# Trunk block: test-time-training scan, gated MLPs, expert layer and latent attention

A Trainium2 kernel in Tile, and a series of changes to it. Each change is traced through the code, then its result is given.

The first part runs a serial scan of 32 steps (`NM`), four to each of eight chunks: every step forms a layer-norm gradient on the vector and scalar engines and accumulates weights in the PSUM tile `wacc`. Most of the rest of that part (gated MLP, `finish` of the chunk before, projections of the next chunk) is one chain of Python generators, and `fill` traces pieces of it until their yielded times cover the running budget. `done` holds back `prepare` until the next chunk's keys, rows and queries are traced, and tags such as `zb`, `pn_sq` and `hid` own one slot each. After it come an expert layer over four position classes and a latent attention with a full softmax, whose results reach HBM through `y`. Tile dependencies order the engines, and the trace order fixes the order in which tiles of one tag take their slots.

## The inputs

The reference program's inputs, by name, type and shape:

~~~text
L0_attn_hidden_states: float32 [4, 512, 512]
L0_attn_position_ids: int32 [4, 512]
L0_attn_q_w: float32 [512, 512]
L0_attn_k_w: float32 [512, 512]
L0_attn_v_w: float32 [512, 512]
L0_attn_o_w: float32 [512, 512]
L0_attn_W1: float32 [32, 16, 16]
L0_attn_b1: float32 [32, 1, 16]
L0_attn_ttt_norm_weight: float32 [32, 16]
L0_attn_ttt_norm_bias: float32 [32, 16]
L0_attn_ttt_lr_weight: float32 [32, 1, 512]
L0_attn_ttt_lr_bias: float32 [32, 1]
L0_attn_learnable_token_idx: float32 [16]
L0_attn_post_norm_weight: float32 [512]
L0_attn_post_norm_bias: float32 [512]
L0_ffn_gate_w: float32 [1408, 512]
L0_ffn_up_w: float32 [1408, 512]
L0_ffn_down_w: float32 [512, 1408]
L0_ffn_gate_s: float32 [1408]
L0_ffn_up_s: float32 [1408]
L0_ffn_down_s: float32 [512]
L1_attn_W_DKV: float32 [512, 128]
L1_attn_b_DKV: float32 [128]
L1_attn_W_UK: float32 [128, 2048]
L1_attn_b_UK: float32 [2048]
L1_attn_W_UV: float32 [128, 2048]
L1_attn_b_UV: float32 [2048]
L1_attn_W_DQ: float32 [512, 384]
L1_attn_b_DQ: float32 [384]
L1_attn_W_UQ: float32 [384, 2048]
L1_attn_b_UQ: float32 [2048]
L1_attn_W_QR: float32 [128, 64]
L1_attn_W_KR: float32 [128, 64]
L1_attn_W_O: float32 [2048, 512]
L1_attn_b_O: float32 [512]
L1_ffn_gate_up_proj: float32 [4, 512, 1024]
L1_ffn_down_proj: float32 [4, 512, 512]
~~~

## The kernel

This version passes the check below. Parts that the changes do not touch are left out, as marked.

~~~python
import math
from contextlib import ExitStack
from itertools import chain
import numpy as np
import concourse.bass as bass
import concourse.tile as tile
from concourse import mybir
from concourse.masks import make_identity
from concourse._compat import with_exitstack
F32 = mybir.dt.float32
AF = mybir.ActivationFunctionType
ALU = mybir.AluOpType
AX = mybir.AxisListType
PSUM = bass.MemoryType.PSUM
P = 128
B, L, HS = 4, 512, 512
NT = B * L
NC = HS // P
NH, HD, K = 32, 16, 16
NM = L // K
NG = 16
W2 = NG * HD
CH = 4
CT = CH * K
NCHUNK = NM // CH
CW = B * CT
NS = 8
RW = 2 * 64 + 4
START = 20.0
GAPS, LAST_GAPS = (11.0, 4.0, 8.0), (8.0, 2.0, 3.0)
TTT_EPS = 1e-6
LN_EPS = 1e-5
INTER = 1408
NI = INTER // P
H, D, KVC, QC, RD = 16, 128, 128, 384, 64
HALF = RD // 2
THETA = 10000.0
NHG = 4
HPG = H // NHG
KQ = P - HALF
E, EI = 4, 512
@with_exitstack
def trunk_kernel(ctx: ExitStack, tc: tile.TileContext, a: dict, out: bass.AP):
    nc = tc.nc
    const = ctx.enter_context(tc.tile_pool(name="const", bufs=1))
    def load(pool, name, shape, src=None, eng=None):
        t = pool.tile(shape, F32, tag=name, name=name)
        (eng or nc.sync).dma_start(out=t, in_=a[name] if src is None else src)
        return t
    ident = const.tile([P, P], F32, tag="ident", name="ident")
    make_identity(nc, ident)
    eps_ln = const.tile([P, 1], F32, tag="eps_ln", name="eps_ln")
    nc.vector.memset(eps_ln, LN_EPS)
    dram = ctx.enter_context(tc.tile_pool(name="dram", bufs=1, space=bass.MemoryType.DRAM))
    yd = dram.tile([B, L, HS], F32, tag="yd", name="yd")
    xe_d = dram.tile([2 * NCHUNK, P, NC, E, 32], F32, tag="xe_d", name="xe_d")
    bo = const.tile([P, HS], F32, tag="bo", name="bo")
    eps_ttt = const.tile([P, 1], F32, tag="eps_ttt", name="eps_ttt")
    nc.vector.memset(eps_ttt, TTT_EPS)
    def rows_of(ap, b):
        return ap[b].rearrange("(j e) d -> j e d", e=E)
    with ExitStack() as px:
        one = px.enter_context(tc.tile_pool(name="b_one", bufs=1))
        wk = px.enter_context(tc.tile_pool(name="b_wk", bufs=2))
        ps_pj = px.enter_context(tc.tile_pool(name="b_pspj", bufs=2, space=PSUM))
        ps_ff = px.enter_context(tc.tile_pool(name="b_psff", bufs=2, space=PSUM))
        ps_dn = px.enter_context(tc.tile_pool(name="b_psdn", bufs=1, space=PSUM))
        ps_st = px.enter_context(tc.tile_pool(name="b_psst", bufs=1, space=PSUM))
        quarters = [slice(32 * q, 32 * q + 32) for q in range(4)]
        def mm(out, lhsT, rhs, start=True, stop=True):
            nc.tensor.matmul(out, lhsT=lhsT, rhs=rhs, start=start, stop=stop, skip_group_check=True)
        def psum():
            return ps_pj.tile([P, 512], F32, tag="pj", name="pj")
        xTs, xns = {}, {}
        def load_rows(t, src, ch, u):
            for b2 in range(2):
                nc.sync.dma_start(
                    out=t[b2 * CT : (b2 + 1) * CT, :], in_=src[2 * u + b2, ch * CT : (ch + 1) * CT, :]
                )
        def row_norm(dst, src, nm):
            st = wk.tile([P, 6], F32, tag="ln_st", name=f"ln_st{nm}")
            mv = wk.tile([P, 2], F32, tag="ln_mv", name=f"ln_mv{nm}")
            nc.vector.bn_stats(out=st, in_=src)
            nc.vector.bn_aggr(out=mv, in_=st)
            rs = wk.tile([P, 1], F32, tag="ln_rs", name=f"ln_rs{nm}")
            nc.scalar.activation(rs, mv[:, 1:2], AF.Sqrt, bias=eps_ln, scale=1.0)
            nc.vector.reciprocal(rs, rs)
            nc.vector.tensor_scalar(dst, src, mv[:, 0:1], rs, ALU.subtract, ALU.mult)
        def transposed(src):
            pt = psum().rearrange("p (c t) -> p c t", c=NC)
            for c in range(NC):
                nc.tensor.transpose(pt[:, c, :], src[:, c * P : (c + 1) * P], ident)
            return pt
        def norm_rows(ch):
            for u in range(2):
                xt = wk.tile([P, HS], F32, tag="xt", name=f"xt{ch}_{u}", bufs=4)
                load_rows(xt, a["x"], ch, u)
                row_norm(xt, xt, f"{ch}_{u}")
                xns[ch, u] = xt
        def norm_turn(ch):
            xTs[ch] = wk.tile([P, NC, CW], F32, tag="xT", name=f"xT{ch}", bufs=3)
            for u in range(2):
                nc.scalar.copy(xTs[ch][:, :, u * P : (u + 1) * P], transposed(xns.pop((ch, u))))
                yield 0.6
        norm_rows(0)
        wk_w = load(one, "wk", [P, NC, HS], a["wk"].rearrange("(c p) o -> p c o", p=P))
        wv_w = load(one, "wv", [P, NC, HS], a["wv"].rearrange("(c p) o -> p c o", p=P))
        def by_head(name):
            return a[name].rearrange("(al r) (be bp h d) -> al r be bp h d", al=4, be=4, bp=2, h=2)[:, 0, :, 0]
        row = {nm: wk.tile([P, HS], F32, tag="yf", name=f"row_{nm}", bufs=4)[:1] for nm in ("gamma", "beta", "dsc", "small")}
# ... lines 111 to 120 left out
        gamma_row = wk.tile([P, HS], F32, tag="xr", name="gamma_row")
        gbeta_row = one.tile([P, HS], F32, tag="gbeta_row", name="gbeta_row")
        lrw = load(one, "lrw", [P, NC, P], a["lrw"].rearrange("(c p) m -> p c m", p=P))
        wq_w = load(one, "wq", [P, NC, HS], a["wq"].rearrange("(c p) o -> p c o", p=P))
        one_row = one.tile([1, P], F32, tag="one_row", name="one_row")
        nc.vector.memset(one_row, 1.0)
        def spread_row(dst, src):
            pr = psum()[:, : src.shape[-1]]
            mm(pr, one_row, src)
            nc.vector.tensor_copy(dst, pr)
        spread_row(gamma_row, row["gamma"])
        spread_row(gbeta_row, row["beta"])
        lrb = one.tile([P, P + K], F32, tag="lrb", name="lrb")
        spread_row(lrb, rows_small)
        tok = lrb[:, P:]
        sel8 = one.tile([NS, P], F32, tag="sel8", name="sel8")
        tok8 = one.tile([NS, 2, 4, HD], F32, tag="tok8", name="tok8")
# ... lines 138 to 144 left out
        w0 = one.tile([P, NC, HD], F32, tag="w0", name="w0")
# ... lines 146 to 152 left out
        by_tok = one.tile([P, 2, 4, HD], F32, tag="by_tok", name="by_tok")
# ... lines 154 to 156 left out
        lrb_s = one.tile([P, NS, 4], F32, tag="lrb_s", name="lrb_s")
# ... lines 158 to 160 left out
        rows_d = [dram.tile([CH, NS, K, B, RW], F32, tag=f"rows{ch}", name=f"rows{ch}") for ch in range(NCHUNK)]
        z_d = [dram.tile([NC * P, B, CT], F32, tag=f"z{ch}", name=f"z{ch}") for ch in range(NCHUNK)]
        k1, q1, rows = {}, {}, {}
        def features(ch, w, got, tag, bufs):
            t = got[ch] = wk.tile([P, NC, CW], F32, tag=tag, name=f"{tag}_{ch}", bufs=bufs)
            for be in range(NC):
                pp = psum()[:, :CW]
                for c in range(NC):
                    mm(pp, w[:, c, be * P : (be + 1) * P], xTs[ch][:, c, :], c == 0, c == NC - 1)
                nc.scalar.copy(t[:, be, :], pp)
                yield 1.72
        def keys(ch):
            return features(ch, wk_w, k1, "k1", 2)
        def queries(ch):
            return features(ch, wq_w, q1, "q1", 3)
        def token_tile(ch, u):
            t = wk.tile([P, NS, RW], F32, tag="rows", name=f"rows_{ch}_{u}")
            view = t.rearrange("p (be h) x -> p be h x", h=2)
            tcols = slice(u * P, (u + 1) * P)
            def split(ap):
                return ap.rearrange("p (be al h d) -> p be al h d", be=NC, al=4, h=2)
            pk = psum()
            for be in range(NC):
                nc.tensor.transpose(pk[:, be * P : (be + 1) * P], k1[ch][:, be, tcols], ident)
            for h in range(2):
                nc.scalar.copy(
                    view[:, :, h, 0:64].rearrange("p be (al d) -> p be al d", d=HD), split(pk)[:, :, :, h, :]
                )
            yield 0.6
            pv = psum()
            for c in range(NC):
                mm(pv, xTs[ch][:, c, tcols], wv_w[:, c, :], c == 0, c == NC - 1)
            for h in range(2):
                nc.vector.tensor_add(
                    view[:, :, h, 64:128].rearrange("p be (al d) -> p be al d", d=HD),
                    split(pv)[:, :, :, h, :],
                    split(gbeta_row)[:, :, :, h, :],
                )
            yield 3.43
            pl = psum()[:, : NS * 4].rearrange("p (s al) -> p s al", s=NS)
            for c in range(NC):
                mm(
                    pl,
                    xTs[ch][:, c, tcols],
                    lrw[:, c, :].rearrange("p (al r) -> p r al", r=32)[:, :NS, :],
                    c == 0,
                    c == NC - 1,
                )
            nc.vector.tensor_add(t[:, :, 128:RW], pl, lrb_s)
            nc.scalar.activation(t[:, :, 128:RW], t[:, :, 128:RW], AF.Sigmoid)
            for b2 in range(2):
                for i in range(CH):
                    p0 = b2 * CT + i * K
                    nc.sync.dma_start(
                        out=rows_d[ch][i, :, :, 2 * u + b2, :].rearrange("s t x -> t s x"), in_=t[p0 : p0 + K]
                    )
            yield 1.0
        def spread(ap):
            return ap.unsqueeze(2).to_broadcast([P, NG, HD])
        def prepare(n):
            ch, i = divmod(n, CH)
            kv = wk.tile([P, B, RW], F32, tag="kv", name=f"kv_{n}", bufs=3)
            nc.sync.dma_start(out=kv, in_=rows_d[ch][i].rearrange("s t b x -> (s t) b x"))
            def at(t, r):
                return t[r].rearrange("p be (b t) -> p b be t", b=B)[:, :, :, i * K : (i + 1) * K]
            sk = wk.tile([P, B, NC, 2, K], F32, tag="sk", name=f"sk_{n}")
            for h in range(2):
                nc.gpsimd.tensor_scalar_mul(sk[:, :, :, h, :], at(k1[ch], slice(0, P)), m2[:, h : h + 1])
            for al, r in enumerate(quarters):
                nc.gpsimd.tensor_copy(
                    wq_bd[r, :, al, HD:].rearrange("p (b be) t -> p b be t", b=B), at(q1[ch], r)
                )
            km = wk.tile([P, B, 4, 2, HD], F32, tag="km", name=f"km_{n}")
            for h in range(2):
                nc.gpsimd.tensor_scalar_mul(
                    km[:, :, :, h, :], kv[:, :, 0:64].rearrange("p b (al d) -> p b al d", d=HD), m2n[:, h : h + 1]
                )
            return dict(
                sk=sk.rearrange("p b be h t -> p (b be) (h t)"), km=km.rearrange("p b al h d -> p (b al) (h d)"), kv=kv
            )
        def weights_out(n):
            flat = wacc.rearrange("p b be d -> p (b be) d")
            for al, r in enumerate(quarters):
                (nc.vector.tensor_copy if al < 2 else nc.scalar.copy)(wq_bd[r, :, al, :HD], flat[r])
            wh = wk.tile([P, NG, 2, HD], F32, tag="wh", name=f"wh_{n}")
            for h in range(2):
                nc.scalar.mul(wh[:, :, h, :], flat, m2[:, h : h + 1])
            return wh.rearrange("p g h d -> p g (h d)")
        def first_product(n, pre):
            pz = ps_st.tile([P, NG, 2 * HD], F32, tag="pz", name=f"pz_{n}")
# ... lines 251 to 261 left out
        def gradient(n, pz, pre):
            z = pz[:, :, :HD]
            s = wk.tile([P, NG], F32, tag="s", name=f"s_{n}")
            nc.vector.tensor_reduce(s, z, AX.X, ALU.add)
            xh = wk.tile([P, NG, HD], F32, tag="xh", name=f"xh_{n}", bufs=1)
            nc.vector.scalar_tensor_tensor(xh, spread(s), -1.0 / HD, z, ALU.mult, ALU.add)
            sq = wk.tile([P, NG, HD], F32, tag="sq", name=f"sq_{n}", bufs=1)
            nc.scalar.activation(sq, xh, AF.Square)
            v = wk.tile([P, NG], F32, tag="v", name=f"v_{n}")
            nc.vector.tensor_reduce(v, sq, AX.X, ALU.add)
            r = wk.tile([P, NG], F32, tag="r", name=f"r_{n}")
            nc.scalar.activation(r, v, AF.Sqrt, bias=eps_ttt, scale=1.0 / HD)
            nc.vector.reciprocal(r, r)
            rl = wk.tile([P, B, 4], F32, tag="rl", name=f"rl_{n}")
            nc.vector.tensor_mul(rl, r.rearrange("p (b al) -> p b al", b=B), pre["kv"][:, :, 128:RW])
            nc.vector.tensor_mul(xh, xh, spread(r))
            pair = wk.tile([P, 2, NG, HD], F32, tag="pair", name=f"pair_{n}", bufs=1)
            def by_batch(ap):
                return ap.rearrange("p (b al) d -> p b (al d)", b=B)
            nc.vector.tensor_mul(
                by_batch(pair[:, 0]),
                by_batch(xh),
                g2.rearrange("p al d -> p (al d)").unsqueeze(1).to_broadcast([P, B, 4 * HD]),
            )
            nc.vector.tensor_add(by_batch(pair[:, 0]), by_batch(pair[:, 0]), pre["kv"][:, :, 64:128])
            nc.vector.tensor_mul(pair[:, 1], pair[:, 0], xh)
            s12 = wk.tile([P, 2, NG], F32, tag="s12", name=f"s12_{n}")
            nc.vector.tensor_reduce(
                s12.rearrange("p k g -> p (k g)"), pair.rearrange("p k g d -> p (k g) d"), AX.X, ALU.add
            )
            u = wk.tile([P, NG, HD], F32, tag="u", name=f"u_{n}", bufs=1)
            nc.vector.scalar_tensor_tensor(u, spread(s12[:, 0, :]), -1.0 / HD, pair[:, 0], ALU.mult, ALU.add)
            nc.vector.tensor_mul(xh, xh, spread(s12[:, 1, :]))
            nc.vector.scalar_tensor_tensor(u, xh, -1.0 / HD, u, ALU.mult, ALU.add)
            g = wk.tile([P, NG, HD], F32, tag="grad", name=f"grad_{n}")
            nc.vector.tensor_mul(g, u, spread(rl.rearrange("p b al -> p (b al)")))
            return g
        def update(n, g, pre):
            for be, r in enumerate(quarters):
                (nc.vector.tensor_copy if be < 2 else nc.scalar.copy)(g_bd[r, :, be, :], g[r])
            for b in range(B):
                for al, r in enumerate(quarters):
                    mm(
                        wacc[r, b].rearrange("p be d -> p (be d)"),
                        pre["km"][:, 4 * b + al, :],
                        g_bd[:, 4 * b + al].rearrange("p be d -> p (be d)"),
                        False,
                        True,
                    )
            flat = gsum.rearrange("p b al d -> p (b al) d")
            nc.vector.scalar_tensor_tensor(flat, g, ntok, flat, ALU.mult, ALU.add)
        zch, zbs = {}, {}
        def queries_out(n, wh):
            po = ps_st.tile([P, NC, 4, K + 1], F32, tag="pso", name=f"pso_{n}")
            for b, r in enumerate(quarters):
                for be in range(NC):
                    mm(po[r, be, :, :K], wh[:, 4 * b + be, :], wq_bd[:, 4 * b + be, :, HD:], be == 0, False)
            return po
        def out_operands(n, g, pz):
            gh = wk.tile([P, NG, 2, HD], F32, tag="gh", name=f"gh_{n}")
            for h in range(2):
                nc.gpsimd.tensor_scalar_mul(gh[:, :, h, :], g, m2[:, h : h + 1])
            for be, r in enumerate(quarters):
                nc.vector.scalar_tensor_tensor(
                    a_bd[r, :, be, :K],
                    pz[r, :, HD:],
                    1.0,
                    mneg[r].unsqueeze(1).to_broadcast([32, NG, K]),
                    ALU.add,
                    ALU.mult,
                )
            return gh
        def emit_out(n, po, gh):
            ch, i = divmod(n, CH)
            for al in range(4):
                for b, r in enumerate(quarters):
                    mm(
                        po[r, :, al, :],
                        gh[:, 4 * b + al].rearrange("p h d -> p (h d)"),
                        a_bd[:, 4 * b + al],
                        False,
                        True,
                    )
            if i == 0:
                zch[ch] = wk.tile([P, NG, CT], F32, tag="zch", name=f"zch_{ch}", bufs=1)
            flat = po.rearrange("p be al t -> p (be al) t")
            nc.vector.tensor_add(zch[ch][:, :, i * K : (i + 1) * K], flat[:, :, :K], spread(bias_o))
            nc.vector.tensor_add(bias_o, bias_o, flat[:, :, K])
            if i == CH - 1:
                dst = z_d[ch].rearrange("(x hd) b t -> hd x b t", hd=32)
                for b, r in enumerate(quarters):
                    nc.sync.dma_start(out=dst[:, :, b, :], in_=zch[ch][r])
                zbs[ch] = wk.tile([P, NC, CW], F32, tag="zb", name=f"zb_{ch}", bufs=1)
                nc.sync.dma_start(out=zbs[ch], in_=z_d[ch].rearrange("(be p) b t -> p be (b t)", p=P))
        gs = load(one, "gs", [P, NI], eng=nc.gpsimd)
        us = load(one, "us", [P, NI], eng=nc.gpsimd)
        dsc = one.tile([P, HS], F32, tag="dsc", name="dsc")
        nc.gpsimd.dma_start(out=row["dsc"], in_=a["dsc"].unsqueeze(0))
        hid, yf = {}, {}
        def gate_up(ch, i):
            if i == 0:
                hid[ch] = wk.tile([P, NI, CW], F32, tag="hid", name=f"hid_{ch}", bufs=1)
            pf = ps_ff.tile([P, 2, CW], F32, tag="pf", name=f"pf_{ch}_{i}")
            for j, nm in enumerate(("wg", "wu")):
                w = wk.tile([P, NC, P], F32, tag=nm, name=f"{nm}_{ch}_{i}")
# ... lines 367 to 369 left out
            sg = wk.tile([P, CW], F32, tag="sg", name=f"sg_{ch}_{i}")
# ... lines 371 to 373 left out
            )
            yield 3.43
        def down(ch, u):
            xr = wk.tile([P, HS], F32, tag="xr", name=f"xr_{ch}_{u}")
            load_rows(xr, a["x"], ch, u)
            pd = ps_dn.tile([P, HS], F32, tag="pd", name=f"pd_{ch}_{u}")
            for i in range(NI):
                w = wk.tile([P, HS], F32, tag="wd", name=f"wd_{ch}_{u}_{i}", bufs=4)
                nc.sync.dma_start(out=w, in_=a["wd"][i * P : (i + 1) * P, :])
                mm(pd, hid[ch][:, i, u * P : (u + 1) * P], w, i == 0, i == NI - 1)
                if i in (3, 7):
                    yield 3.43
            t = wk.tile([P, HS], F32, tag="yf", name=f"yf_{ch}_{u}", bufs=4)
            nc.vector.tensor_mul(t, pd, dsc)
            nc.gpsimd.tensor_add(xr, xr, brow)
            nc.gpsimd.tensor_add(t, t, xr)
            yf[ch, u] = t
            yield 2.57
        ch8 = one.tile([NS, 4, 32], F32, tag="ch8", name="ch8")
        for j, name in enumerate(("gamma", "beta")):
# ... lines 394 to 396 left out
        by_ch = one.tile([P, NS], F32, tag="by_ch", name="by_ch")
# ... lines 398 to 400 left out
        wo = one.tile([P, NC, HS], F32, tag="wo", name="wo")
        ones16 = one.tile([P, P], F32, tag="ones16", name="ones16")
        nc.vector.tensor_scalar_mul(ones16, bones, 1.0 / HD)
        onesd = one.tile([P, P], F32, tag="onesd", name="onesd")
        nc.vector.memset(onesd, 1.0 / HS)
        brow = one.tile([P, HS], F32, tag="brow", name="brow")
        def finish_constants():
            nc.sync.dma_start(out=wo, in_=a["wo"].rearrange("(c p) o -> p c o", p=P))
            spread_row(dsc, row["dsc"])
            pt = psum()[:, :NS]
            nc.tensor.transpose(pt, ch8.rearrange("s al x -> s (al x)"), ident[:NS, :NS])
            nc.vector.tensor_copy(by_ch, pt)
            yield 1.0
            pr = psum()
            for c in range(NC):
                pnb_b = wk.tile([P, P], F32, tag="pnb_b", name=f"pnb_b{c}")
                nc.vector.tensor_copy(pnb_b, pnb[:, c : c + 1].to_broadcast([P, P]))
                mm(pr, pnb_b, wo[:, c, :], c == 0, c == NC - 1)
            nc.vector.tensor_copy(brow, pr)
            for c in range(NC):
                nc.vector.tensor_scalar_mul(wo[:, c, :], wo[:, c, :], pnw[:, c : c + 1])
            yield 3.43
        ones32 = one.tile([P, P], F32, tag="ones32", name="ones32")
        nc.vector.memset(ones32, 1.0 / 32)
        buv16 = one.tile([H, D], F32, tag="buv16", name="buv16")
        nc.gpsimd.dma_start(out=buv16, in_=a["b_UV"].rearrange("(h d) -> h d", d=D))
        buv_b = one.tile([P, H, 32], F32, tag="buv_b", name="buv_b")
        nc.gpsimd.dma_start(out=bo, in_=a["b_O"].unsqueeze(0).to_broadcast([P, HS]))
        def value_bias(hg):
            if hg == 0:
                pt = psum()[:, :H]
                nc.tensor.transpose(pt, buv16, ident[:H, :H])
                nc.vector.tensor_copy(buv_b, pt.unsqueeze(2).to_broadcast([P, H, 32]))
            pb = psum()
            for h, r in enumerate(quarters):
                w = wk.tile([P, HS], F32, tag="wd", name=f"wob_{hg}_{h}", bufs=4)
                nc.sync.dma_start(out=w, in_=a["W_O"][(4 * hg + h) * D : (4 * hg + h + 1) * D, :])
                mm(pb[r], buv_b[:, 4 * hg + h, :], w)
            part = wk.tile([P, HS], F32, tag="xt", name=f"bo_part{hg}", bufs=4)
            nc.vector.tensor_copy(part, pb)
            yield 1.3
            pb = psum()
            mm(pb, ones32, part)
            nc.vector.tensor_add(bo, pb, bo)
            yield 0.86
        def finish(ch):
            zb = zbs.pop(ch)
            sq = wk.tile([P, NC, CW], F32, tag="pn_sq", name=f"pn_sq_{ch}", bufs=1)
            nc.scalar.activation(sq, zb, AF.Square)
            for j in range(2):
                half = zb[:, 2 * j : 2 * j + 2].rearrange("p c t -> p (c t)")
                pv = psum()
                mm(pv, ones16, sq[:, 2 * j : 2 * j + 2].rearrange("p c t -> p (c t)"))
                rs = wk.tile([P, 512], F32, tag="pn_rs", name=f"pn_rs_{ch}_{j}", bufs=1)
                nc.scalar.activation(rs, pv, AF.Sqrt, bias=eps_ttt, scale=1.0)
                nc.vector.reciprocal(rs, rs)
                nc.vector.tensor_mul(half, half, rs)
            for be in range(NC):
                nc.scalar.activation(
                    zb[:, be], zb[:, be], AF.Identity, bias=beta_ch[:, be : be + 1], scale=gamma_ch[:, be : be + 1]
                )
            nc.gpsimd.tensor_add(zb, zb, q1[ch])
            yield 1.72
            pm = psum()[:, :CW]
            for be in range(NC):
                mm(pm, onesd, zb[:, be], be == 0, be == NC - 1)
            nc.vector.tensor_sub(zb, zb, pm.unsqueeze(1).to_broadcast([P, NC, CW]))
            nc.scalar.activation(sq, zb, AF.Square)
            yield 1.72
            pt = psum()
            rt = wk.tile([P, 2], F32, tag="pn_rt", name=f"pn_rt_{ch}")
            for u in range(2):
                for be in range(NC):
                    mm(pt[:, u : u + 1], sq[:, be, u * P : (u + 1) * P], onesd[:, :1], be == 0, be == NC - 1)
            nc.scalar.activation(rt, pt[:, :2], AF.Sqrt, bias=eps_ttt, scale=1.0)
            nc.vector.reciprocal(rt, rt)
            for u in range(2):
                po = psum()
                for be in range(NC):
                    mm(po, zb[:, be, u * P : (u + 1) * P], wo[:, be, :], be == 0, be == NC - 1)
                t = yf.pop((ch, u))
                nc.vector.scalar_tensor_tensor(t, po, rt[:, u : u + 1], t, ALU.mult, ALU.add)
                for b2 in range(2):
                    nc.sync.dma_start(
                        out=yd[2 * u + b2, ch * CT : (ch + 1) * CT, :], in_=t[b2 * CT : (b2 + 1) * CT, :]
                    )
                xt = wk.tile([P, HS], F32, tag="xt", name=f"x1_{ch}_{u}", bufs=4)
                row_norm(xt, t, f"1_{ch}_{u}")
                xns[ch, u] = xt
                yield 4.4
            for u in range(2):
                xs = wk.tile([P, NC, E, 32], F32, tag="xs", name=f"xs_{ch}_{u}")
                nc.scalar.copy(xs, transposed(xns.pop((ch, u))).rearrange("p c (j e) -> p c e j", e=E))
                nc.sync.dma_start(out=xe_d[2 * ch + u], in_=xs)
                yield 0.6
        def between(ch):
            fin = finish(ch - 1) if ch > 0 else iter(())
            for i in range(NI):
                yield from gate_up(ch, i)
                if i == NI - 3:
                    yield from take(fin, 1)
            if ch == 0:
                yield from finish_constants()
            extra = value_bias(ch - 1) if 1 <= ch <= NHG else iter(())
            nxt = iter(())
            if ch + 1 < NCHUNK:
                nxt = chain(
                    norm_turn(ch + 1), keys(ch + 1), token_tile(ch + 1, 0), token_tile(ch + 1, 1), queries(ch + 1)
                )
            else:
                yield from fin
            for u in range(2):
                dn = down(ch, u)
                for j in range(3):
                    yield from take(nxt, 2)
                    yield from take(dn, 1)
                    yield from take(fin, 1)
            yield from extra
            yield from nxt
            done.add(ch + 1)
            yield from fin
            if ch + 2 < NCHUNK:
                norm_rows(ch + 2)
        def take(it, k):
            for _ in range(k):
                v = next(it, None)
                if v is not None:
                    yield v
        done = {0}
        work = chain(*(between(ch) for ch in range(NCHUNK)))
        due = 0.0
        def fill(us):
            nonlocal due
            due += us
            while due > 0 and (v := next(work, None)) is not None:
                due -= v
        norm_rows(1)
        for _ in chain(keys(0), token_tile(0, 0), token_tile(0, 1), queries(0)):
            pass
        nc.vector.tensor_add(tok, tok, tinv)
        nc.vector.tensor_scalar(tok, tok, 0.0, 1.0 / HD, ALU.max, ALU.mult)
        ntok = one.tile([P, 1], F32, tag="ntok", name="ntok")
        nc.vector.tensor_scalar_mul(ntok, tok[:, K - 1 : K], -1.0)
        m2n = one.tile([P, 2], F32, tag="m2n", name="m2n")
        nc.vector.tensor_scalar_mul(m2n, m2, ntok)
        mneg = one.tile([P, K], F32, tag="mneg", name="mneg")
        nc.vector.tensor_add(mneg, cmask[:, 0, :], cmask[:, 1, :])
        nc.vector.tensor_mul(mneg, mneg, tok)
        pt = psum()[:, :P]
        mm(pt, sel8, tok8.rearrange("s j al d -> s (j al d)"))
        nc.vector.tensor_copy(by_tok.rearrange("p j al d -> p (j al d)"), pt)
        g2, b0 = by_tok[:, 0], by_tok[:, 1]
        nc.vector.tensor_mul(g2, g2, g2)
        def centre(t):
            s = one.tile([P, 4], F32, tag="cen", name="cen")
            nc.vector.tensor_reduce(s, t, AX.X, ALU.add)
            nc.vector.scalar_tensor_tensor(
                t, s.unsqueeze(2).to_broadcast([P, 4, HD]), -1.0 / HD, t, ALU.mult, ALU.add
            )
        centre(w0)
        centre(b0)
        wacc = ps_st.tile([P, B, NC, HD], F32, tag="wacc", name="wacc")
        mm(wacc, ident, w0.unsqueeze(1).to_broadcast([P, B, NC, HD]))
        gsum = one.tile([P, B, 4, HD], F32, tag="gsum", name="gsum")
        nc.vector.tensor_scalar_mul(gsum, b0.unsqueeze(1).to_broadcast([P, B, 4, HD]), 1.0 / HD)
        def zeroed(name, shape):
            t = one.tile(shape, F32, tag=name, name=name)
            nc.gpsimd.memset(t, 0.0)
            return t
        wq_bd = zeroed("wq_bd", [P, NG, 4, 2 * HD])
        g_bd = zeroed("g_bd", [P, NG, 4, HD])
        a_bd = zeroed("a_bd", [P, NG, 4, K + 1])
        for be, r in enumerate(quarters):
            nc.vector.tensor_copy(a_bd[r, :, be, K : K + 1], ntok[r].unsqueeze(1).to_broadcast([32, NG, 1]))
        bias_o = one.tile([P, NG], F32, tag="bias_o", name="bias_o")
        bsel = one.tile([P, 4], F32, tag="bsel", name="bsel")
        nc.vector.tensor_add(
            bsel,
            bones.rearrange("p (be h t) -> p be h t", be=4, h=2)[:, :, 0, 0],
            bones.rearrange("p (be h t) -> p be h t", be=4, h=2)[:, :, 1, 0],
        )
        b0h = one.tile([P, 4, 2, HD], F32, tag="b0h", name="b0h")
        for h in range(2):
            nc.vector.tensor_scalar(b0h[:, :, h, :], b0, m2[:, h : h + 1], 1.0 / HD, ALU.mult, ALU.mult)
        pb = psum()
        for b in range(B):
            for al in range(4):
                mm(
                    pb[quarters[b], :NG].rearrange("p (be al) -> p be al", be=4)[:, :, al],
                    b0h[:, al].rearrange("p h d -> p (h d)"),
                    bsel,
                )
        nc.vector.tensor_copy(bias_o, pb[:, :NG])
        fill(START)
        pre = prepare(0)
        for n in range(NM):
            wh = weights_out(n)
            pz = first_product(n, pre)
            po = queries_out(n, wh)
            g = gradient(n, pz, pre)
            gh = out_operands(n, g, pz)
            gaps = GAPS if n // CH + 1 < NCHUNK else LAST_GAPS
            fill(gaps[0])
            update(n, g, pre)
            fill(gaps[1])
            emit_out(n, po, gh)
            fill(gaps[2])
            if n + 1 < NM:
                while (n + 1) // CH not in done:
                    fill(1.0)
                pre = prepare(n + 1)
        fin = finish(NCHUNK - 1)
        for _ in chain(take(fin, 2), work, fin):
            pass
    ypool = ctx.enter_context(tc.tile_pool(name="ypool", bufs=1, reuse_waits="tile"))
    y = [ypool.tile([P, E, HS], F32, tag=f"y{b}", name=f"y{b}") for b in range(B)]
    lat = ctx.enter_context(tc.tile_pool(name="lat", bufs=1, reuse_waits="tile"))
    ckv = lat.tile([P, B, L], F32, tag="ckv", name="ckv")
    cq = lat.tile([P, QC // P, B, L], F32, tag="cq", name="cq")
    with tc.tile_pool(name="d_one", bufs=1, reuse_waits="tile") as one, tc.tile_pool(
        name="d_wk", bufs=2, reuse_waits="tile"
    ) as wk, tc.tile_pool(name="d_ps", bufs=2, space=PSUM) as psp:
        xe = one.tile([P, 2 * NCHUNK, NC, E, 32], F32, tag="xe", name="xe")
        for k in range(2 * NCHUNK):
            nc.sync.dma_start(out=xe[:, k], in_=xe_d[k])
        wdkv = load(one, "W_DKV", [P, NC, KVC], a["W_DKV"].rearrange("(c p) o -> p c o", p=P), nc.gpsimd)
        wdq = load(one, "W_DQ", [P, NC, QC], a["W_DQ"].rearrange("(c p) o -> p c o", p=P), nc.gpsimd)
        bdkv = load(one, "b_DKV", [P, 1], eng=nc.gpsimd)
        bdq = load(one, "b_DQ", [P, QC // P], eng=nc.gpsimd)
        def weights(e):
            gu = wk.tile([P, NC, 2 * EI], F32, tag="gu", name=f"gu_{e}")
            nc.sync.dma_start(out=gu, in_=a["gu"][e].rearrange("(c p) o -> p c o", p=P))
            dn = wk.tile([P, EI // P, HS], F32, tag="dn", name=f"dn_{e}")
            nc.scalar.dma_start(out=dn, in_=a["dn"][e].rearrange("(c p) o -> p c o", p=P))
            return gu, dn
        def product(e, ps, w, col):
            for c in range(NC):
                nc.tensor.matmul(
                    ps, lhsT=w[:, c, col : col + P], rhs=xe[:, :, c, e, :], start=(c == 0), stop=(c == NC - 1)
                )
        def by_chunk(ap):
            return ap.rearrange("p (k b j) -> p k b j", k=NCHUNK, b=B)
        def by_batch(ap):
            return ap.rearrange("p b (k j) -> p k b j", k=NCHUNK)
        ws = {0: weights(0)}
        for b in range(B):
            nc.sync.dma_start(out=y[b], in_=rows_of(yd, b))
        for e in range(E):
            for m in range(1 + QC // P):
                pl = psp.tile([P, B * P], F32, tag="pl", name=f"lat_{e}_{m}")
                cols = slice(e * P, (e + 1) * P)
                if m == 0:
                    product(e, pl, wdkv, 0)
                    dst, bias = ckv[:, :, cols], bdkv
                else:
                    product(e, pl, wdq, (m - 1) * P)
                    dst, bias = cq[:, m - 1, :, cols], bdq[:, m - 1 : m]
                nc.vector.tensor_scalar_add(by_batch(dst), by_chunk(pl), bias)
        for e in range(E):
            gu, dn = ws.pop(e)
            if e + 1 < E:
                ws[e + 1] = weights(e + 1)
            inter = wk.tile([P, EI // P, B * P], F32, tag="inter", name=f"inter_{e}")
            for i in range(EI // P):
                pg = psp.tile([P, B * P], F32, tag="pg", name=f"epg_{e}_{i}")
                product(e, pg, gu, i * P)
                pu = psp.tile([P, B * P], F32, tag="pu", name=f"epu_{e}_{i}")
                product(e, pu, gu, EI + i * P)
                sg = wk.tile([P, B * P], F32, tag="sg", name=f"esg_{e}_{i}")
# ... lines 670 to 673 left out
            for b in range(B):
                po = psp.tile([P, HS], F32, tag="po", name=f"epo_{e}_{b}")
# ... lines 676 to 685 left out
    with ExitStack() as px:
        one = px.enter_context(tc.tile_pool(name="e_one", bufs=1))
        wk = px.enter_context(tc.tile_pool(name="e_wk", bufs=2))
        ps_pj = px.enter_context(tc.tile_pool(name="e_pspj", bufs=3, space=PSUM))
        ps_sc = px.enter_context(tc.tile_pool(name="e_pssc", bufs=3, space=PSUM))
        ps_tr = px.enter_context(tc.tile_pool(name="e_pstr", bufs=2, space=PSUM))
        scale = 1.0 / math.sqrt(D)
        trig_k = one.tile([P, L], F32, tag="trig_k", name="trig_k")
        nc.sync.dma_start(out=trig_k[RD:, :], in_=a["trig"])
        trig_q = one.tile([P, L], F32, tag="trig_q", name="trig_q")
# ... lines 696 to 698 left out
        def head_bias(name, wr):
            bias = load(one, name, [P, H])
            pb = ps_pj.tile([P, L], F32, tag="pj", name=f"pb_{name}")
            nc.tensor.matmul(pb[RD:, :H], lhsT=wr, rhs=bias, start=True, stop=True)
            nc.vector.tensor_copy(bias[RD:, :], pb[RD:, :H])
            return bias
# ... lines 705 to 707 left out
        lv = one.tile([P, B, E, KVC], F32, tag="lv", name="lv")
        for b in range(B):
            pt = ps_tr.tile([P, E, P], F32, tag="tr", name=f"lv_tr_{b}")
# ... lines 711 to 713 left out
        def turned(w, nm):
            pt = ps_tr.tile([P, HPG, P], F32, tag="tr", name=f"ptw_{nm}")
            for h in range(HPG):
                nc.tensor.transpose(pt[:, h, :], w[:, h, :], ident)
            t = wk.tile([P, HPG, P], F32, tag="wt", name=f"wt_{nm}")
            nc.scalar.copy(t, pt)
            return t
        def group_weights(hg):
            c = slice(hg * HPG * D, (hg + 1) * HPG * D)
            def loaded(name, src, bufs=2):
                t = wk.tile([P, HPG, src.shape[-1] // HPG], F32, tag=name, name=f"{name}_{hg}", bufs=bufs)
                nc.sync.dma_start(out=t, in_=src.rearrange("p (h d) -> p h d", h=HPG))
                return t
            def fold(w, wr, nm):
                wt = turned(w, f"{nm}_{hg}")
                pw = ps_pj.tile([P, HPG, RD], F32, tag="pj", name=f"pw_{nm}_{hg}")
                for h in range(HPG):
                    nc.tensor.matmul(pw[:, h, :], lhsT=wt[:, h, :], rhs=wr, start=True, stop=True)
                nc.scalar.copy(w[:, :, RD:], pw)
# ... lines 733 to 735 left out
            ow = wk.tile([P, HPG, HS], F32, tag="ow", name=f"ow_{hg}", bufs=1)
# ... lines 737 to 741 left out
            vo = wk.tile([P, HPG, HS], F32, tag="vo", name=f"vo_{hg}")
            for h in range(HPG):
                pv = ps_pj.tile([P, HS], F32, tag="pj", name=f"pvo_{hg}_{h}")
# ... lines 745 to 747 left out
        def rotate(t, ps, bias, trig, nm):
            mid = RD + HALF
            t1 = wk.tile([P, L], F32, tag="t1", name=f"t1_{nm}")
            nc.vector.scalar_tensor_tensor(
                t1[RD:mid, :], ps[RD:mid, :], bias[RD:mid, :], trig[RD:mid, :], ALU.add, ALU.mult
            )
            t2 = wk.tile([P, L], F32, tag="t2", name=f"t2_{nm}")
            nc.vector.scalar_tensor_tensor(
                t2[RD:mid, :], ps[mid:, :], bias[mid:, :], trig[mid:, :], ALU.add, ALU.mult
            )
            nc.vector.tensor_sub(t[RD:mid, :], t1[RD:mid, :], t2[RD:mid, :])
        def queries_keys(hg, b, h, w):
            nm = f"{hg}_{b}_{h}"
            hh = hg * HPG + h
            kT = wk.tile([P, L], F32, tag="kT", name=f"kT_{nm}")
            pk = ps_pj.tile([P, L], F32, tag="pj", name=f"pk_{nm}")
# ... lines 764 to 766 left out
            qT = wk.tile([P, L], F32, tag="qT", name=f"qT_{nm}")
            pq = ps_pj.tile([P, L], F32, tag="pj", name=f"pq_{nm}")
# ... lines 769 to 776 left out
        def softmax(qT, kT, nm):
            pr = wk.tile([P, E, L], F32, tag="pr", name=f"prob_{nm}")
            for i in range(E):
                ps = ps_sc.tile([P, L], F32, tag="sc", name=f"sc_{nm}_{i}")
                nc.tensor.matmul(ps, lhsT=qT[:KQ, i * P : (i + 1) * P], rhs=kT[:KQ, :], start=True, stop=True)
                mx = wk.tile([P, 1], F32, tag="mx", name=f"mx_{nm}_{i}", bufs=4)
                nc.vector.tensor_reduce(mx, ps, AX.X, ALU.max, negate=True)
                sm = wk.tile([P, 1], F32, tag="sm", name=f"sm_{nm}_{i}", bufs=4)
                nc.scalar.activation(pr[:, i, :], ps, AF.Exp, bias=mx, scale=1.0, accum_out=sm)
                nc.vector.reciprocal(sm, sm)
                nc.vector.tensor_scalar_mul(pr[:, i, :], pr[:, i, :], sm)
            return pr
        def context(pr, b, ctxT, h, nm):
            prT = wk.tile([P, E, L], F32, tag="prT", name=f"prT_{nm}")
            for i in range(E):
                pt = ps_tr.tile([P, E, P], F32, tag="tr", name=f"tr_{nm}_{i}")
# ... lines 793 to 795 left out
            pc = ps_pj.tile([P, L], F32, tag="pj", name=f"pc_{nm}")
# ... lines 797 to 801 left out
        def project_out(hg, b, w, ctxT):
            for e in range(E):
                po = ps_pj.tile([P, HS], F32, tag="pj", name=f"po_{hg}_{b}_{e}")
# ... lines 805 to 812 left out
                nc.vector.tensor_add(y[b][:, e, :], po, y[b][:, e, :])
            if hg == NHG - 1:
                nc.sync.dma_start(out=rows_of(out, b), in_=y[b])
        units = [(hg, b, h) for hg in range(NHG) for b in range(B) for h in range(HPG)]
        ws, cs, qk, probs = {}, {}, {}, {}
        ws[0] = group_weights(0)
        for i in range(len(units) + 2):
            if i < len(units):
                hg, b, h = units[i]
                if h == 0:
                    if b == 1 and hg + 1 < NHG:
                        ws[hg + 1] = group_weights(hg + 1)
                    cs[hg, b] = wk.tile([P, HPG, L], F32, tag="ctxT", name=f"ctxT_{hg}_{b}")
# ... lines 826 to 833 left out
def _constants():
# ... lines 835 to 842 left out
    return {
# ... lines 844 to 846 left out
        "tinv": np.tile((np.float32(1.0) / (i + 1).astype(np.float32))[None], (P, 1)),
# ... lines 848 to 862 left out
    def by_part(v):
        return v.reshape(-1, P).T
    def tiles(w):
        return w.reshape(NI, P, NC, P).transpose(0, 3, 2, 1)
# ... lines 867 to 904 left out
def kernel(**inputs):
    import concourse.bacc as _bacc
    from concourse.bass_utils import run_bass_kernel_spmd as _run
    nc = _bacc.Bacc("TRN2", target_bir_lowering=False, num_devices=1)
    given = {k: np.asarray(v) for k, v in inputs.items()}
    arrays, args = {}, {}
    for name, v in {**_layout(given), **_constants()}.items():
        v = np.ascontiguousarray(v)
        arrays[f"in_{name}"] = v
        args[name] = nc.dram_tensor(f"in_{name}", v.shape, mybir.dt.from_np(v.dtype), kind="ExternalInput").ap()
    out = nc.dram_tensor("out_0", (B, L, HS), F32, kind="ExternalOutput").ap()
# ... lines 916 to 920 left out
~~~

## The check

Each version is built for the chip and then run in the instruction-level simulator with its race detector on. The run must end, and the outputs must be finite and agree with the reference within bounds. A version can fail by a data race (a PSUM bank conflict among them), a semaphore race, a deadlock, NaN or inf, wrong values, a read of memory that it has not written, or a refusal by the build. The simulator fills memory that was never written with NaN and refuses most reads of bytes that still belong to an earlier tile. Tile gives a tile its slot at its first write; tiles of one tag take their slots in the order in which the code first writes them, while other ready work may be reordered; a deadlock over slots is found when the kernel is built.

## Change 1, to the kernel above

~~~diff
--- before.py
+++ after.py
@@ -507,8 +507,7 @@
                 nxt = chain(
                     norm_turn(ch + 1), keys(ch + 1), token_tile(ch + 1, 0), token_tile(ch + 1, 1), queries(ch + 1)
                 )
-            else:
-                yield from fin
+            extra = value_bias(ch - 1) if 1 <= ch <= NHG else iter(())
             for u in range(2):
                 dn = down(ch, u)
                 for j in range(3):
~~~

The last pass of `between` no longer drains `fin` before its `down` loop, so `finish(6)` is interleaved with `down(7, u)`, and `extra` is assigned a second time. Two things are to be checked: whether every use of the single-buffered `zb_6` in `finish(6)` is traced before `emit_out(31)` first writes `zb_7`, and whether `finish(6)` is done with `pn_sq_6` before `take(fin, 2)` writes `pn_sq_7`.

Tag `zb` has `bufs=1`, and `emit_out(31)` writes `zb_7` by `nc.sync.dma_start(out=zbs[ch], ...)`. `between(7)` starts at 664.98 of yielded time; `START`, 28 steps of 23.0 and one gate `fill(1.0)` give 665.0. Three steps of 13.0 plus `gaps[0]` and `gaps[1]` make 714.0, which is 49.02 inside it. After 39.45 of `gate_up` and `fin`, pieces of `down` and `fin` alternate, starting at 39.45, 42.88, 44.60, 48.03, 52.43 and 55.00. The `u = 1` matmuls reading `zb_6` start at 55.00, so they are traced after that DMA.

The `pt` matmuls, last readers of `pn_sq_6`, lie in the piece at 48.03, before `take(fin, 2)`. That place holds. The second `extra` only replaces an unstarted generator.

`fill(gaps[2])` reaches 52.02 and traces nothing. `take(fin, 2)` then takes `pj` tiles for `pv`, `pv` and `pm`, ahead of the `u = 1` `po`, also `pj`. `po` follows `pv`; `pv` needs the square of `zb_7`; `zb_7` needs the only `zb` slot; the matmuls into `po` free that slot. The circle is closed.

Verdict: it deadlocks.

Result: the version deadlocked.

~~~text
DeadlockException: Deadlock detected!
Tile zb_7_8197 (needed by I-8198, InstDMACopy from kernel.py::355) is waiting for a slot of tag 'zb' of pool 'b_wk' (bufs=1); all of that tag's slots are held by zb_6_7401.
If the tiles on a line above must be live at the same time, raise bufs= for their tag or give some of them another tag.
  line 915, in kernel: with tile.TileContext(nc) as tc:
~~~

## Change 2, to the kernel above

~~~diff
--- before.py
+++ after.py
@@ -26,8 +26,8 @@
 CW = B * CT
 NS = 8
 RW = 2 * 64 + 4
-START = 20.0
-GAPS, LAST_GAPS = (11.0, 4.0, 8.0), (8.0, 2.0, 3.0)
+START = 17.0
+STEP_A, STEP_B, STEP_C = 11.0, 4.0, 8.0
 TTT_EPS = 1e-6
 LN_EPS = 1e-5
 INTER = 1408
@@ -501,14 +501,12 @@
                     yield from take(fin, 1)
             if ch == 0:
                 yield from finish_constants()
-            extra = value_bias(ch - 1) if 1 <= ch <= NHG else iter(())
             nxt = iter(())
             if ch + 1 < NCHUNK:
                 nxt = chain(
                     norm_turn(ch + 1), keys(ch + 1), token_tile(ch + 1, 0), token_tile(ch + 1, 1), queries(ch + 1)
                 )
-            else:
-                yield from fin
+            extra = value_bias(ch - 1) if 1 <= ch <= NHG else iter(())
             for u in range(2):
                 dn = down(ch, u)
                 for j in range(3):
@@ -599,12 +597,11 @@
             po = queries_out(n, wh)
             g = gradient(n, pz, pre)
             gh = out_operands(n, g, pz)
-            gaps = GAPS if n // CH + 1 < NCHUNK else LAST_GAPS
-            fill(gaps[0])
+            fill(STEP_A)
             update(n, g, pre)
-            fill(gaps[1])
+            fill(STEP_B)
             emit_out(n, po, gh)
-            fill(gaps[2])
+            fill(STEP_C)
             if n + 1 < NM:
                 while (n + 1) // CH not in done:
                     fill(1.0)
~~~

`START` drops to 17.0, all steps use one set of `fill` amounts, `extra` is assigned later, and the last pass interleaves `fin` with `down`. Two things are to be checked: whether all reads of `zb_6` in `finish(6)` are traced before `emit_out(31)` first writes `zb_7`, and whether `k1`, `q1` and `rows_d` of each next chunk are fully written in trace order before `prepare` reads them.

`fill` traces a piece while the summed budget exceeds the yields already traced. `between(7)` starts at 664.98, and the last readers of `zb_6`, the `u = 1` matmuls into `po`, start 55.00 inside it. Step 28 opens with a budget of 665.0; two steps of 23.0 and `STEP_A` of step 30 make 722.0, which is 57.02 inside. Those reads are traced in step 30. Before `emit_out(31)` the budget is 749.0 against 735.01 for all of `work`, so `finish(6)` has ended when `zb_7` takes the slot.

`nxt` chains `keys`, both `token_tile` calls and `queries`; `done.add(ch + 1)` follows `yield from nxt`, and `prepare` waits for it. Budgets 109, 201, 293, 385 and 477 exceed the starts 86.04, 183.25, 280.46, 377.67 and 474.88. Before `prepare(24)`, 569.0 against 569.93 costs one `fill(1.0)`; before `prepare(28)`, 662.0 against 664.98 costs three. Each loop ends with `k1`, `q1` and `rows_d` written in trace order. The moved `extra` is still bound before `yield from extra`.

Verdict: it passes the check.

Result: the version passed the check.

## Change 3, on top of change 2

~~~diff
--- before.py
+++ after.py
@@ -515,7 +515,6 @@
                     yield from take(fin, 1)
             yield from extra
             yield from nxt
-            done.add(ch + 1)
             yield from fin
             if ch + 2 < NCHUNK:
                 norm_rows(ch + 2)
@@ -603,11 +602,8 @@
             emit_out(n, po, gh)
             fill(STEP_C)
             if n + 1 < NM:
-                while (n + 1) // CH not in done:
-                    fill(1.0)
                 pre = prepare(n + 1)
-        fin = finish(NCHUNK - 1)
-        for _ in chain(take(fin, 2), work, fin):
+        for _ in chain(work, finish(NCHUNK - 1)):
             pass
     ypool = ctx.enter_context(tc.tile_pool(name="ypool", bufs=1, reuse_waits="tile"))
     y = [ypool.tile([P, E, HS], F32, tag=f"y{b}", name=f"y{b}") for b in range(B)]
~~~

The `done` gate before `prepare(n + 1)` is removed, and the tail now runs the rest of `work` before any of `finish(NCHUNK - 1)`. Two things are to be checked: whether the `fill` budgets alone trace all of `queries(ch + 1)` into `q1` before `prepare` first reads that chunk, and whether `finish(6)` has traced its last use of `zb_6` before `emit_out(31)` writes `zb_7`.

`prepare(28)` copies `at(q1[ch], r)` into `wq_bd`, reading all four `be` blocks of `q1[7]`. `features` writes one block per yield of 1.72, and `queries(7)` is the last of `nxt`. The passes sum to 86.04, four times 97.21 and twice 95.05, so `between(6)` ends at 664.98 and its last four pieces start at 658.10, 659.82, 661.54 and 663.26. The budget before `prepare(28)` is 17.0 plus 28 steps of 23.0, which is 661.0. Blocks 0 and 1 are traced; blocks 2 and 3 are not. At `prepare(24)` 569.0 still passed the last start, 568.21, so this is the first break.

Tag `q1` has `bufs=3`, so `q1[7]` took over the slot of `q1[4]` at its first write. No earlier write covers blocks 2 and 3, and the copy reads bytes that still belong to `q1[4]`. On a chip these would be stale queries.

Before `emit_out(31)` the budget is 745.0 against 735.01 for all of `work`, so `finish(6)` is complete. The `zb` place holds.

Verdict: it reads memory that it has not written, or goes out of bounds.

Result: the version read memory that it had not written, or went out of bounds.

~~~text
RuntimeError: Attempt to read data for sbuf tensor q1_7_7403 (id: 1122) accessed memory that's potentially conflicting with
  - q1_4_4331 (line 165, id: 669)
~~~

## Change 4, to the kernel above

~~~diff
--- before.py
+++ after.py
@@ -501,14 +501,12 @@
                     yield from take(fin, 1)
             if ch == 0:
                 yield from finish_constants()
-            extra = value_bias(ch - 1) if 1 <= ch <= NHG else iter(())
             nxt = iter(())
             if ch + 1 < NCHUNK:
                 nxt = chain(
                     norm_turn(ch + 1), keys(ch + 1), token_tile(ch + 1, 0), token_tile(ch + 1, 1), queries(ch + 1)
                 )
-            else:
-                yield from fin
+            extra = value_bias(ch - 1) if 1 <= ch <= NHG else iter(())
             for u in range(2):
                 dn = down(ch, u)
                 for j in range(3):
~~~

The `extra` assignment moves below `nxt`, and the last pass of `between` takes `fin` in turns with `down` instead of draining it first. Two things are to be checked: whether `LAST_GAPS` lets `finish(6)` trace its last read of `zb_6` before `emit_out(31)` first writes `zb_7`, and whether `finish(6)` has finished with `pn_sq_6` before the tail's `take(fin, 2)` writes `pn_sq_7`.

`LAST_GAPS` gives each of steps 28 to 30 a budget of 13.0, and step 31 adds 8.0 and 2.0 before `emit_out(31)`. The gate leaves 665.0 at step 28, against 664.98 where `between(7)` starts, so 49.02 of that pass is covered. Eleven `gate_up` yields and one of `fin` use 39.45. Then `down` 3.43, `fin` 1.72, `down` 3.43, `fin` 4.4 and `down` 2.57 follow, so the `u = 1` matmuls on `zb_6` start at 55.00. They are traced after the DMA that first writes `zb_7`.

The `pt` matmuls read `pn_sq_6` last, in the `fin` piece at 48.03, which is traced before the tail. `pn_sq` is in order, and the moved `extra` is bound before its use.

In the tail `take(fin, 2)` writes `pv`, `pv` and `pm` of `finish(7)`, all tag `pj`, and `work` reaches the `u = 1` `po` only after them. `zb_7` waits for the single `zb` slot, held until the matmuls into `po`; `po` waits its turn behind `pv`; `pv` multiplies the square of `zb_7`. Nothing in the ring can start.

Verdict: it deadlocks.

Result: the version deadlocked.

~~~text
DeadlockException: Deadlock detected!
Tile zb_7_8197 (needed by I-8198, InstDMACopy from kernel.py::355) is waiting for a slot of tag 'zb' of pool 'b_wk' (bufs=1); all of that tag's slots are held by zb_6_7401.
If the tiles on a line above must be live at the same time, raise bufs= for their tag or give some of them another tag.
  line 914, in kernel: with tile.TileContext(nc) as tc:
~~~
